# Reordering of the attention tail, feed-forward weight loads and last-tile layer-norm finish in a hand-synchronised attention plus int8-FFN kernel

A Trainium2 kernel in raw Bass for eight cores, reviewed for correctness before it was run.

## The reference

~~~python
import numpy as np
import jax
import jax.numpy as jnp
def _softmax(x, axis=-1):
    return jax.nn.softmax(x, axis=axis)
def _gelu(x):
    return jax.nn.gelu(x, approximate=True)
def _silu(x):
    return jax.nn.silu(x)
def _sigmoid(x):
    return jax.nn.sigmoid(x)
def _layernorm(x, axis=-1, eps=1e-5):
    m = jnp.mean(x, axis=axis, keepdims=True)
    v = jnp.var(x, axis=axis, keepdims=True)
    return (x - m) / jnp.sqrt(v + eps)
def _scatter_add(tgt, idx, src, axis=0):
    return tgt.at[idx].add(src)
def _segment_sum(src, seg, n):
    return jax.ops.segment_sum(src, seg, n)
kernel_name = 'mk_seq_postln_d1_jaxref_2048_e02376'
def setup_inputs(seed: int = 0):
    np.random.seed(seed)
    _w = jnp.asarray
    def _L0_attn_setup():
        import jax, jax.numpy as jnp
        import numpy as np
        D_MODEL = 2048
        NUM_HEADS = 16
        HEAD_DIM = D_MODEL // NUM_HEADS
        LAYER_IDX = 0
        NUM_LAYERS = 13
        REINIT_LAMBDA = 0.8
        def _heads(t, B, S):
            return t.reshape(B, S, NUM_HEADS, HEAD_DIM).transpose(0, 2, 1, 3)
        key = jax.random.key(seed)
        ks = jax.random.split(key, 8)
        B, S = (2, 2048)
        x = jax.random.normal(ks[0], (B, S, D_MODEL), dtype=jnp.float32)
        init = 1.0 / np.sqrt(D_MODEL)
        def w(k):
            return jax.random.uniform(k, (D_MODEL, D_MODEL), dtype=jnp.float32, minval=-init, maxval=init)
        lam_init = REINIT_LAMBDA * ((LAYER_IDX + 1) / NUM_LAYERS)
        return {'x': x, 'q1_w': w(ks[1]), 'k1_w': w(ks[2]), 'q2_w': w(ks[3]), 'k2_w': w(ks[4]), 'v_w': w(ks[5]), 'o_w': w(ks[6]), 'lambda_param': jnp.full((NUM_HEADS,), lam_init, dtype=jnp.float32)}
    _L0_attn_in = _L0_attn_setup()
    def _L0_ffn_setup():
        import jax, jax.numpy as jnp
        import numpy as np
        EPS = 1e-07
        def per_token_quant_int8(x, eps=EPS):
            absmax = jnp.max(jnp.abs(x), axis=-1, keepdims=True)
            scale = jnp.maximum(absmax, eps) / 127.0
            q = jnp.clip(jnp.round(x / scale), -128, 127).astype(jnp.int8)
            return (q, scale)
        key = jax.random.key(seed)
        k1, k2, k3, k4 = jax.random.split(key, 4)
        B, S, IN, OUT = (4, 4096, 2048, 2048)
        x = jax.random.normal(k1, (B, S, IN), dtype=jnp.float32)
        weight = jax.random.randint(k2, (OUT, IN), -127, 128, dtype=jnp.int32).astype(jnp.int8)
        w_scale = jax.random.uniform(k3, (OUT, 1), dtype=jnp.float32) * 0.01 + 0.0001
        bias = jax.random.normal(k4, (OUT,), dtype=jnp.float32)
        return {'x': x, 'weight': weight, 'w_scale': w_scale, 'bias': bias}
    _L0_ffn_in = _L0_ffn_setup()
    _d = {
        "L0_attn_x": _L0_attn_in["x"],
        "L0_attn_q1_w": _L0_attn_in["q1_w"],
        "L0_attn_k1_w": _L0_attn_in["k1_w"],
        "L0_attn_q2_w": _L0_attn_in["q2_w"],
        "L0_attn_k2_w": _L0_attn_in["k2_w"],
        "L0_attn_v_w": _L0_attn_in["v_w"],
        "L0_attn_o_w": _L0_attn_in["o_w"],
        "L0_attn_lambda_param": _L0_attn_in["lambda_param"],
        "L0_ffn_weight": _L0_ffn_in["weight"],
        "L0_ffn_w_scale": _L0_ffn_in["w_scale"],
        "L0_ffn_bias": _L0_ffn_in["bias"],
    }
    _x0 = _d["L0_attn_x"]
    _d["L0_attn_x"] = jax.random.normal(jax.random.fold_in(jax.random.key(seed), 1), (8, 2048, 2048), dtype=_x0.dtype)
    del _x0
    return _d
def reference(L0_attn_x, L0_attn_q1_w, L0_attn_k1_w, L0_attn_q2_w, L0_attn_k2_w, L0_attn_v_w, L0_attn_o_w, L0_attn_lambda_param, L0_ffn_weight, L0_ffn_w_scale, L0_ffn_bias):
    def _L0_attn_ref(x, q1_w, k1_w, q2_w, k2_w, v_w, o_w, lambda_param):
        import jax, jax.numpy as jnp
        import numpy as np
        D_MODEL = 2048
        NUM_HEADS = 16
        HEAD_DIM = D_MODEL // NUM_HEADS
        LAYER_IDX = 0
        NUM_LAYERS = 13
        REINIT_LAMBDA = 0.8
        def _heads(t, B, S):
            return t.reshape(B, S, NUM_HEADS, HEAD_DIM).transpose(0, 2, 1, 3)
        B, S, _ = x.shape
        q1 = _heads(x @ q1_w.T, B, S)
        k1 = _heads(x @ k1_w.T, B, S)
        q2 = _heads(x @ q2_w.T, B, S)
        k2 = _heads(x @ k2_w.T, B, S)
        v = _heads(x @ v_w.T, B, S)
        scale = jnp.sqrt(jnp.float32(HEAD_DIM))
        attn1 = jax.nn.softmax(jnp.einsum('bhqd,bhkd->bhqk', q1, k1) / scale, axis=-1)
        attn2 = jax.nn.softmax(jnp.einsum('bhqd,bhkd->bhqk', q2, k2) / scale, axis=-1)
        lam = lambda_param.reshape(1, NUM_HEADS, 1, 1)
        out = jnp.einsum('bhqk,bhkd->bhqd', attn1 - lam * attn2, v)
        out = out.transpose(0, 2, 1, 3).reshape(B, S, D_MODEL)
        return out @ o_w.T
    def _L0_ffn_ref(x, weight, w_scale, bias):
        import jax, jax.numpy as jnp
        import numpy as np
        EPS = 1e-07
        def per_token_quant_int8(x, eps=EPS):
            absmax = jnp.max(jnp.abs(x), axis=-1, keepdims=True)
            scale = jnp.maximum(absmax, eps) / 127.0
            q = jnp.clip(jnp.round(x / scale), -128, 127).astype(jnp.int8)
            return (q, scale)
        q, in_scale = per_token_quant_int8(x)
        acc = jnp.einsum('bsk,nk->bsn', q, weight, preferred_element_type=jnp.int32)
        out = acc.astype(jnp.float32) * in_scale * w_scale[:, 0] + bias
        return out.astype(jnp.float16)
    x = L0_attn_x
    x = _layernorm(x + _L0_attn_ref(x, L0_attn_q1_w, L0_attn_k1_w, L0_attn_q2_w, L0_attn_k2_w, L0_attn_v_w, L0_attn_o_w, L0_attn_lambda_param), axis=-1)
    x = _layernorm(x + _L0_ffn_ref(x, L0_ffn_weight, L0_ffn_w_scale, L0_ffn_bias), axis=-1)
    return x
~~~

## The kernel before

This version passed the check below.

~~~python
from contextlib import ExitStack
import numpy as np
import concourse.bass as bass
import concourse.mybir as mybir
from concourse.bass_utils import run_bass_kernel_spmd
F32 = mybir.dt.float32
BF16 = mybir.dt.bfloat16
F16 = mybir.dt.float16
I8 = mybir.dt.int8
AX = mybir.AxisListType.X
OP = mybir.AluOpType
AF = mybir.ActivationFunctionType
D = 2048
S = 2048
H = 16
NC_ = 16
NT = 16
NB = 4
NM = 5
GPH = NB * NM
NSTEP = H * NT
WSLOTS = 7
PVLAG = 8
NPC = 4
PCH = NC_ // NPC
NPRE = 3
HC = H - 1
FILL = (3, 12, 9, 0, 3, 12, 12, 12, 3, 12, 12, 12, 3, 12, 12, 12)
TB_MAJOR = (0, H - 1)
INV_SQRT_HD = 1.0 / np.sqrt(128.0)
MAGIC = 12582912.0
LN_EPS = 1e-5
Q_EPS = 1e-7
INV_D = 1.0 / 2048.0
INV127 = 1.0 / 127.0
def group_of(h, grp):
    if h in TB_MAJOR:
        return grp // NM, grp % NM
    return grp % NB, grp // NB
def group_at(h, tb, m):
    return GPH * h + (tb * NM + m if h in TB_MAJOR else m * NB + tb)
def fill_units():
    units, g = [], 0
    for i in range(NPRE):
        for qr in range(4):
            units.append([(i, qr, g, c) for c in range(HC if i == 0 else H)])
            g += 1
    for a, b, n in ((0, 1, 12), (4, 5, HC)):
        units[a], units[b] = units[a][:n] + units[b][:n], units[a][n:] + units[b][n:]
    return [u for grp in units for u in grp]
FUNITS = fill_units()
NFG = 4 * NPRE
FREST = sum(FILL)
FMID = (FREST + len(FUNITS)) // 2
def first_moment(i):
    return i + 1 if i <= NPRE else 2 * i - 1
def first_col(i):
    return 4 if 1 <= i < NPRE else 0
def last_moment(i):
    return i + 5 if i < 2 else min(2 * i + 4, i + NT + 1)
def fill_span(qt):
    return sum(FILL[:qt]), sum(FILL[:qt + 1])
def fill_groups(lo, hi):
    return [u[2] for u in FUNITS[lo:hi] if u[3] == (HC if u[0] == 0 else H) - 1]
def build_program():
    nc = bass.Bass("TRN2", target_bir_lowering=False)
    xt_d = nc.dram_tensor("xT", [NB, 128, NC_ * 512], F32, kind="ExternalInput").ap()
    x_d = nc.dram_tensor("x", [NT, 4, 128, 512], F32, kind="ExternalInput").ap()
    w_d = nc.dram_tensor("wqkv", [H * NM, NPC, 128, PCH * 128], F32, kind="ExternalInput").ap()
    wo_d = nc.dram_tensor("wo", [NC_, 4, 128, 512], F32, kind="ExternalInput").ap()
    wf_d = nc.dram_tensor("wffn", [NC_, 4, 128, 512], I8, kind="ExternalInput").ap()
    wob_d = nc.dram_tensor("wob", [NC_, 4, 128, 512], BF16).ap()
    wsb_d = nc.dram_tensor("wsb", [128, D], F32, kind="ExternalInput").ap()
    bb_d = nc.dram_tensor("bb", [128, D], F32, kind="ExternalInput").ap()
    lam_d = nc.dram_tensor("lam", [128, H], F32, kind="ExternalInput").ap()
    out_d = nc.dram_tensor("out", [S, D], F32, kind="ExternalOutput").ap()
    osc_d = nc.dram_tensor("osc", [NT, 128, HC * 128], BF16).ap()
    with ExitStack() as top:
        E = top.enter_context
        def sems(*names):
            return [E(nc.semaphore(n)) for n in names]
        sLAM, = sems("sLAM")
        sX = [sems(*[f"sX{tb}{p}" for p in range(NPC)]) for tb in range(NB)]
        sW = sems(*[f"sW{i}" for i in range(WSLOTS)])
        sPJ, sEV, sS, sEXP, sST, sD, sPV, sOE, sVT = sems(
            "sPJ", "sEV", "sS", "sEXP", "sST", "sD", "sPV", "sOE", "sVT")
        sDT = sems("sDT0", "sDT1", "sDT2", "sDT3")
        sOW = sems("sOW0", "sOW1")
        sWC, = sems("sWC")
        sWO = sems("sWO0", "sWO1", "sWO2", "sWO3")
        sWF = sems("sWF0", "sWF1", "sWF2", "sWF3")
        sCB, sOC0, sOC1 = sems("sCB", "sOC0", "sOC1")
        sOC = [sOC0, sOC1]
        sPU, sPX, sOF0, sOF1 = sems("sPU", "sPX", "sOF0", "sOF1")
        sOF = [sOF0, sOF1]
        sXI = sems("sXI0", "sXI1", "sXI2", "sXI3")
        sXJ = sems("sXJ0", "sXJ1", "sXJ2", "sXJ3")
        sOS = sems("sOS0", "sOS1", "sOS2", "sOS3")
        sTQ = sems("sTQ0", "sTQ1")
        sA, sF, sZ, sSQ, sQ, sZ2, sVC, sNF, sNL, sNE, sVAR, sSD, sRN, sGC, sFE = sems(
            "sA", "sF", "sZ", "sSQ", "sQ", "sZ2", "sVC", "sNF", "sNL", "sNE", "sVAR", "sSD", "sRN", "sGC", "sFE")
        scale_all = E(nc.sbuf_tensor("scale_all", [128, NT], F32))
        o15 = E(nc.sbuf_tensor("o15", [128, S], BF16))
        xw = E(nc.sbuf_tensor("xw", [128, NC_ * S], BF16))
        psS = [E(nc.psum_tensor("psS0", [128, 1024], F32)), E(nc.psum_tensor("psS1", [128, 1024], F32))]
        psP = E(nc.psum_tensor("psP", [128, 1024], F32))
        psO = E(nc.psum_tensor("psO", [128, 1024], F32))
        blk = E(nc.Block())
        with ExitStack() as pc:
            C = pc.enter_context
            xr1 = C(nc.sbuf_tensor("xr1", [128, D], F32))
            oc1 = C(nc.sbuf_tensor("oc1", [128, HC * 128], BF16))
            st = C(nc.sbuf_tensor("st", [128, 24], F32))
            stp = C(nc.sbuf_tensor("stp", [128, 4 * NPRE], F32))
            mv = C(nc.sbuf_tensor("mv", [128, 4], F32))
            lv = C(nc.sbuf_tensor("lv", [128, 16], F32))
            xr0 = C(nc.sbuf_tensor("xr0", [128, D], F32))
            xr = [xr0, xr1, C(nc.sbuf_tensor("xr2", [128, D], F32))]
            wfa = C(nc.sbuf_tensor("wfa", [128, 4 * D], BF16))
            oc = [C(nc.sbuf_tensor("oc0", [128, HC * 128], BF16)), oc1]
            wfb = C(nc.sbuf_tensor("wfb", [128, (NC_ - 4) * D], BF16))
            xr.append(C(nc.sbuf_tensor("xr3", [128, D], F32)))
            wsb = C(nc.sbuf_tensor("wsb_sb", [128, D], F32))
            bb = C(nc.sbuf_tensor("bb_sb", [128, D], F32))
            qb = C(nc.sbuf_tensor("qb", [128, D], BF16))
            tf = C(nc.sbuf_tensor("tf", [128, 1024], F32))
            qt_ = [C(nc.sbuf_tensor("qT0", [128, NC_, 128], BF16))]
            f16 = C(nc.sbuf_tensor("f16", [128, 1024], F16))
            qt_.append(C(nc.sbuf_tensor("qT1", [128, NC_, 128], BF16)))
            dump = C(nc.sbuf_tensor("dump", [128, 1024], BF16))
        with ExitStack() as pa:
            A = pa.enter_context
            wr = A(nc.sbuf_tensor("wr", [128, WSLOTS * 2048], BF16))
            qk = [A(nc.sbuf_tensor("qk0", [128, 4 * S], BF16))]
            vt = A(nc.sbuf_tensor("vt", [128, 2 * S], BF16))
            vv = [A(nc.sbuf_tensor("vv0", [128, NT, 128], BF16))]
            p1 = A(nc.sbuf_tensor("p1", [128, 4 * S], BF16))
            p2 = A(nc.sbuf_tensor("p2", [128, 3 * S], BF16))
            dt = [A(nc.sbuf_tensor("dt0", [128, NT, 512], BF16)), A(nc.sbuf_tensor("dt1", [128, NT, 512], BF16))]
            qk.append(A(nc.sbuf_tensor("qk1", [128, 4 * S], BF16)))
            vv.append(A(nc.sbuf_tensor("vv1", [128, NT, 128], BF16)))
            ot = A(nc.sbuf_tensor("ot", [128, 1024], BF16))
            lam_sb = A(nc.sbuf_tensor("lam_sb", [128, H], F32))
            neglam = A(nc.sbuf_tensor("neglam", [128, H], F32))
            acc = A(nc.sbuf_tensor("acc", [128, 16], F32))
            ss = A(nc.sbuf_tensor("ss", [128, 4], F32))
            rr = A(nc.sbuf_tensor("rr", [128, 4], F32))
            gg = A(nc.sbuf_tensor("gg", [128, 2], F32))
            def add_fill(ve, g):
                i, qr = g // 4, g % 4
                ve.wait_ge(sPU, g + 1)
                if qr == 0:
                    ve.wait_ge(sXI[i], 16)
                z = xr[i][:, qr * 512:(qr + 1) * 512]
                ve.scalar_tensor_tensor(z, psP[:, (g % 2) * 512:(g % 2) * 512 + 512], 1.0, z, OP.mult, OP.add,
                                        accum_out=stp[:, g:g + 1]).then_inc(sPX, 1)
            banks = [psP[:, 0:512], psP[:, 512:1024], psO[:, 0:512], psO[:, 512:1024],
                     psS[0][:, 0:512], psS[0][:, 512:1024], psS[1][:, 0:512], psS[1][:, 512:1024]]
            def vturned(h):
                return 16 * (NB + h)
            def wcount(i):
                return 16 * (i // WSLOTS + (0 if i % WSLOTS < NM else 1))
            def wf_at(c, lo, hi):
                return wfa[:, c * D + lo:c * D + hi] if c < 4 else wfb[:, (c - 4) * D + lo:(c - 4) * D + hi]
            def dest(h, tb, m):
                if m == 0:
                    return vt[:, (h % 2) * S + tb * 512:(h % 2) * S + (tb + 1) * 512]
                return qk[h % 2][:, (m - 1) * S + tb * 512:(m - 1) * S + (tb + 1) * 512]
            @blk.gpsimd
            def _(g):
                def wload(i):
                    g.dma_start(
                        out=wr[:, (i % WSLOTS) * 2048:(i % WSLOTS + 1) * 2048].rearrange("p (q t) -> p q t", q=NPC),
                        in_=w_d[i].rearrange("q p t -> p q t")).then_inc(sW[i % WSLOTS], 16)
                def xpiece(tb, p):
                    w = PCH * 512
                    g.dma_start(out=xw[:, tb * 8192 + p * w:tb * 8192 + (p + 1) * w],
                                in_=xt_d[tb][:, p * w:(p + 1) * w]).then_inc(sX[tb][p], 16)
                def wpiece(i, p):
                    w = PCH * 128
                    g.dma_start(out=wr[:, i * 2048 + p * w:i * 2048 + (p + 1) * w],
                                in_=w_d[i, p]).then_inc(sX[0][p], 16)
                for n in range(NB * NPC):
                    tb, p = n // NPC, n % NPC
                    if tb >= 1:
                        ob, op = (n - 3) // NPC, (n - 3) % NPC
                        g.wait_ge(sX[ob][op], 16 * (NM + 1) if ob == 0 else 16)
                    xpiece(tb, p)
                    if tb == 0:
                        for i in range(NM):
                            wpiece(i, p)
                wload(5)
                wload(6)
                for i in range(WSLOTS, H * NM):
                    old = i - WSLOTS
                    freed = group_at(old // NM, NB - 1, old % NM) + 1
                    g.wait_ge(sPJ, max(freed, GPH + 2 * old) if old < 2 * WSLOTS else freed)
                    if wcount(i) > 16:
                        g.wait_ge(sW[i % WSLOTS], wcount(i) - 16)
                    wload(i)
                    if i % 4 == 0 and i >= 16:
                        g.dma_start(out=wob_d[i // 4 - 4], in_=wo_d[i // 4 - 4]).then_inc(sWC, 16)
            @blk.sync
            def _(sy):
                sy.dma_start(out=lam_sb[:], in_=lam_d).then_inc(sLAM, 16)
                def vtrans(h, tb, n):
                    sy.wait_ge(sEV, group_at(h, tb + n - 1, 0) + 1)
                    if tb == 0:
                        if h >= 2:
                            sy.wait_ge(sPV, NB * (h - 1))
                        if h >= 1:
                            sy.wait_ge(sVT, vturned(h - 1))
                    sy.dma_start_transpose(out=vv[h % 2][:, 4 * tb:4 * (tb + n), :],
                                           in_=vt[:, (h % 2) * S + tb * 512:(h % 2) * S + (tb + n) * 512]
                                           ).then_inc(sVT, 16)
                def dtrans(s):
                    b, j = s // 4, s % 4
                    sy.wait_ge(sD, s + 1)
                    if b >= 1:
                        sy.wait_ge(sDT[j], 16 * b)
                    if b >= 2:
                        sy.wait_ge(sPV, b - 1)
                    sy.dma_start_transpose(
                        out=dt[b % 2][:, :, j * 128:(j + 1) * 128],
                        in_=p1[:, j * S:(j + 1) * S]).then_inc(sDT[j], 16)
                def owrite(b):
                    h, qb = b // 4, b % 4
                    sy.wait_ge(sOE, b + 1)
                    if b >= 2:
                        sy.wait_ge(sOW[b % 2], 16 * (b // 2))
                    sy.dma_start(
                        out=osc_d[qb * 4:qb * 4 + 4, :, h * 128:(h + 1) * 128].rearrange("j p t -> p j t"),
                        in_=ot[:, (b % 2) * 512:(b % 2) * 512 + 512].rearrange("p (j t) -> p j t", j=4),
                    ).then_inc(sOW[b % 2], 16)
                def vstep(h):
                    return max((group_at(h, NB - 1, 0) - GPH * h + 1) * NC_ // 20, PVLAG - 3)
                for tb in range(NB):
                    vtrans(0, tb, 1)
                for s in range(NSTEP):
                    dtrans(s)
                    if s // NT + 1 < H and s % NT == vstep(s // NT + 1):
                        vtrans(s // NT + 1, 0, NB)
                    if s % 4 == 3 and s >= PVLAG + 1 and (s - PVLAG - 1) // 4 < NB * HC:
                        owrite((s - PVLAG - 1) // 4)
            @blk.tensor
            def _(te):
                def proj_first(tb, p, m):
                    g = tb * NM + m
                    if m == 0:
                        if tb == 0 and p == 0:
                            te.wait_ge(sX[0][1], 16 * (NM + 1))
                        te.wait_ge(sX[tb][p], 16 * (NM + 1) if tb == 0 else 16)
                    if p == 0 and g >= 8:
                        te.wait_ge(sEV, g - 7)
                    for c in range(p * PCH, (p + 1) * PCH):
                        mm = te.matmul(banks[g % 8], wr[:, m * 2048 + c * 128:m * 2048 + (c + 1) * 128],
                                       xw[:, tb * 8192 + c * 512:tb * 8192 + (c + 1) * 512],
                                       start=(c == 0), stop=(c == NC_ - 1))
                    if p == NPC - 1:
                        mm.then_inc(sPJ, 1)
                def proj(h, u):
                    grp, c = u // NC_, u % NC_
                    tb, m = group_of(h, grp)
                    g, i = GPH * h + grp, NM * h + m
                    if c == 0:
                        if tb == 0:
                            te.wait_ge(sW[i % WSLOTS], wcount(i))
                        te.wait_ge(sEV, max(g - 1, GPH))
                    mm = te.matmul(
                        psP[:, (g % 2) * 512:(g % 2) * 512 + 512],
                        wr[:, (i % WSLOTS) * 2048 + c * 128:(i % WSLOTS) * 2048 + (c + 1) * 128],
                        xw[:, tb * 8192 + c * 512:tb * 8192 + (c + 1) * 512],
                        start=(c == 0), stop=(c == NC_ - 1))
                    if c == NC_ - 1:
                        mm.then_inc(sPJ, 1)
                def score(s, j):
                    h, qt = s // NT, s % NT
                    a, half = j // 2, j % 2
                    k = 4 * s + j
                    if qt == 0:
                        te.wait_ge(sEV, group_at(h, NB - 1, 2 * a + 2) + 1)
                    if k >= 2:
                        te.wait_ge(sEXP, k - 1)
                    q = qk[h % 2][:, 2 * a * S + qt * 128:2 * a * S + (qt + 1) * 128]
                    for n in range(2):
                        k0 = (2 * a + 1) * S + half * 1024 + n * 512
                        mm = te.matmul(psS[k % 2][:, n * 512:(n + 1) * 512], q,
                                       qk[h % 2][:, k0:k0 + 512], start=True, stop=True)
                    mm.then_inc(sS, 1)
                def pv(b, kt):
                    h = b // 4
                    if kt == 0:
                        for j in range(4):
                            te.wait_ge(sDT[j], 16 * (b + 1))
                        te.wait_ge(sVT, vturned(h))
                        if b >= 2:
                            te.wait_ge(sOE, b - 1)
                    mm = te.matmul(psO[:, (b % 2) * 512:(b % 2) * 512 + 512],
                                   vv[h % 2][:, kt, :], dt[b % 2][:, kt, :],
                                   start=(kt == 0), stop=(kt == NT - 1))
                    if kt == NT - 1:
                        mm.then_inc(sPV, 1)
                for tb in range(NB):
                    for p in range(NPC):
                        for m in range(NM):
                            proj_first(tb, p, m)
                def fill(n):
                    i, qr, g, c = FUNITS[n]
                    if c == 0:
                        if g % 4 == 0:
                            te.wait_ge(sOF[i % 2], 16 * (i // 2 + 1))
                        te.wait_ge(sEV, GPH * H)
                        if g >= 2:
                            te.wait_ge(sPX, g - 1)
                    if g == 0 and c % 4 == 0:
                        te.wait_ge(sWO[c // 4], 64)
                    if c == HC:
                        te.wait_ge(sOE, NB * HC + 1)
                        lhs = o15[:, i * 128:(i + 1) * 128]
                    else:
                        lhs = oc[i % 2][:, c * 128:(c + 1) * 128]
                    last = c == (HC if i == 0 else H) - 1
                    mm = te.matmul(psP[:, (g % 2) * 512:(g % 2) * 512 + 512], lhs,
                                   xw[:, c * D + qr * 512:c * D + (qr + 1) * 512], start=(c == 0), stop=last)
                    if last:
                        mm.then_inc(sPU, 1)
                for s in range(NSTEP):
                    h, qt = s // NT, s % NT
                    for j in range(4):
                        score(s, j)
                        if h + 1 < H:
                            for u in range(qt * 20 + j * 5, qt * 20 + j * 5 + 5):
                                proj(h + 1, u)
                        else:
                            u0, u1 = fill_span(qt)
                            for u in range(u0 + (u1 - u0) * j // 4, u0 + (u1 - u0) * (j + 1) // 4):
                                fill(u)
                        if s >= PVLAG and (s - PVLAG) % 4 == 0:
                            for kt in range(4 * j, 4 * j + 4):
                                pv((s - PVLAG) // 4, kt)
                for kt in range(NT):
                    pv(NB * H - 2, kt)
                for u in range(FREST, FMID):
                    fill(u)
                for half in range(2):
                    te.wait_ge(sEXP, 4 * NSTEP - 1 + half)
                    te.wait_ge(sOE, NB * HC + 1)
                    for n in range(2):
                        mm = te.matmul(psS[half][:, n * 512:(n + 1) * 512], o15[:, 0:128],
                                       xw[:, HC * D + half * 1024 + n * 512:HC * D + half * 1024 + (n + 1) * 512],
                                       start=True, stop=True)
                    mm.then_inc(sA, 1)
                for u in range(FMID, len(FUNITS)):
                    fill(u)
                for kt in range(NT):
                    pv(NB * H - 1, kt)
            @blk.scalar
            def _(sc):
                def oevac(b):
                    sc.wait_ge(sPV, b + 1)
                    if 2 <= b < NB * HC:
                        sc.wait_ge(sOW[b % 2], 16 * (b // 2))
                    sc.copy(ot[:, (b % 2) * 512:(b % 2) * 512 + 512] if b < NB * HC
                            else o15[:, (b % NB) * 512:(b % NB) * 512 + 512],
                            psO[:, (b % 2) * 512:(b % 2) * 512 + 512]).then_inc(sOE, 1)
                for s in range(NSTEP):
                    for j in range(4):
                        k = 4 * s + j
                        a, half = j // 2, j % 2
                        if j == 0 and s >= 4:
                            sc.wait_ge(sDT[s % 4], 16 * (s // 4))
                        if j == 2 and s >= 3:
                            sc.wait_ge(sD, s - 2)
                        sc.wait_ge(sS, k + 1)
                        base = (s % 4) * S if a == 0 else (s % 3) * S
                        out = (p1 if a == 0 else p2)[:, base + half * 1024:base + half * 1024 + 1024]
                        sc.activation(out, psS[k % 2][:], AF.Exp, scale=INV_SQRT_HD,
                                      accum_out=acc[:, (s % 4) * 4 + j:(s % 4) * 4 + j + 1]).then_inc(sEXP, 1)
                        if j == 1 and s >= PVLAG + 1 and (s - PVLAG - 1) % 4 == 0:
                            oevac((s - PVLAG - 1) // 4)
            @blk.vector
            def _(ve):
                def evac(g):
                    h, grp = g // GPH, g % GPH
                    tb, m = group_of(h, grp)
                    ve.wait_ge(sPJ, g + 1)
                    if tb == 0 and m == 0 and h >= 2:
                        ve.wait_ge(sVT, vturned(h - 2))
                    src = banks[g % 8] if h == 0 else psP[:, (g % 2) * 512:(g % 2) * 512 + 512]
                    ve.tensor_copy(dest(h, tb, m), src).then_inc(sEV, 1)
                def combine(s):
                    h, r = s // NT, s % 2
                    a4 = (s % 4) * 4
                    pa_, pb_ = p1[:, (s % 4) * S:(s % 4 + 1) * S], p2[:, (s % 3) * S:(s % 3 + 1) * S]
                    ve.wait_ge(sEXP, 4 * s + 4)
                    ve.tensor_tensor(ss[:, 2 * r:2 * r + 2], acc[:, a4:a4 + 4:2], acc[:, a4 + 1:a4 + 4:2],
                                     OP.add).then_inc(sST, 1)
                    ve.wait_ge(sST, 4 * s + 1)
                    ve.reciprocal(rr[:, 2 * r:2 * r + 2], ss[:, 2 * r:2 * r + 2]).then_inc(sST, 1)
                    ve.wait_ge(sST, 4 * s + 2)
                    ve.tensor_scalar(gg[:, r:r + 1], rr[:, 2 * r + 1:2 * r + 2], neglam[:, h:h + 1], None,
                                     OP.mult).then_inc(sST, 1)
                    ve.tensor_scalar(pa_, pa_, rr[:, 2 * r:2 * r + 1], None, OP.mult).then_inc(sST, 1)
                    ve.wait_ge(sST, 4 * s + 4)
                    ve.scalar_tensor_tensor(pa_, pb_, gg[:, r:r + 1], pa_, OP.mult, OP.add).then_inc(sD, 1)
                ve.wait_ge(sLAM, 16)
                ve.tensor_scalar(neglam[:], lam_sb[:], -1.0, None, OP.mult)
                for g in range(GPH):
                    evac(g)
                for s in range(NSTEP):
                    h, qt = s // NT, s % NT
                    if s >= 1:
                        combine(s - 1)
                    if h + 1 < H:
                        for grp in range(qt * 20 // NC_, (qt + 1) * 20 // NC_):
                            evac(GPH * (h + 1) + grp)
                    else:
                        for g in fill_groups(*fill_span(qt)):
                            add_fill(ve, g)
                combine(NSTEP - 1)
                for g in fill_groups(FREST, FMID):
                    add_fill(ve, g)
        def moments(e, tick, n, scol, col, late=0):
            e.wait_ge(sSQ, 2 * n)
            m, x2 = mv[:, 0:1], mv[:, 1:2]
            var, r0, t = (lv[:, col + j:col + j + 1] for j in range(3))
            r, nb = lv[:, col + 4:col + 5], lv[:, col + 5:col + 6]
            tick(e.tensor_tensor(mv[:, 2:4], st[:, scol:scol + 2], st[:, scol + 2:scol + 4], OP.add))
            tick(e.tensor_scalar(mv[:, 0:2], mv[:, 2:4], INV_D, None, OP.mult))
            tick(e.tensor_tensor(t, m, m, OP.mult))
            tick(e.tensor_tensor(t, x2, t, OP.subtract))
            if late:
                e.tensor_scalar(var, t, LN_EPS, None, OP.add).then_inc(sVAR, 1)
                e.wait_ge(sSD, late)
                tick(e.reciprocal(r0, lv[:, col + 3:col + 4]))
            else:
                tick(e.tensor_scalar(var, t, LN_EPS, None, OP.add))
                tick(e.tensor_tensor(r0, var, lv[:, 15:16], OP.pow))
            tick(e.tensor_tensor(t, r0, r0, OP.mult))
            tick(e.tensor_tensor(t, t, var, OP.mult))
            tick(e.tensor_scalar(t, t, -0.5, 1.5, OP.mult, OP.add))
            tick(e.tensor_tensor(r, r0, t, OP.mult))
            tick(e.tensor_tensor(t, m, r, OP.mult))
            e.tensor_scalar(nb, t, -1.0, None, OP.mult).then_inc(sRN, 1)
        psA = psS
        psF = [[psP, psO], psS]
        @blk.gpsimd
        def _(g):
            def woload(c):
                g.wait_ge(sPJ, group_at(H - 1, c // 4, NM - 1) + 1)
                g.dma_start(out=xw[:, c * D:(c + 1) * D].rearrange("p (q t) -> p q t", q=4),
                            in_=wob_d[c].rearrange("q p t -> p q t")).then_inc(sWO[c // 4], 16)
            def ocfirst(i):
                b = NB * (HC - 1) + i // 4
                g.wait_ge(sOW[b % 2], 16 * (b // 2 + 1))
                if i >= 2:
                    g.wait_ge(sPU, 4 * (i - 1))
                    g.wait_ge(sOF[i % 2], 16 * (i // 2))
                g.dma_start(out=oc[i % 2][:], in_=osc_d[i]).then_inc(sOF[i % 2], 16)
            def xload(i):
                g.dma_start(out=xr[i % 4][:].rearrange("p (q t) -> p q t", q=4),
                            in_=x_d[i].rearrange("q p t -> p q t")).then_inc(sXI[i % 4], 16)
            def wfload(c):
                g.dma_start(out=wf_at(c, 0, D).rearrange("p (q t) -> p q t", q=4),
                            in_=wf_d[c].rearrange("q p t -> p q t")).then_inc(sWF[c // 4], 16)
            def at_step(h, qt):
                g.wait_ge(sS, 4 * (NT * h + qt))
            g.wait_ge(sPJ, GPH * HC)
            at_step(HC - 1, 1)
            xload(0)
            g.wait_ge(sWC, 16 * NC_)
            for c in range(8):
                at_step(HC - 1, 4 + c)
                woload(c)
            g.wait_ge(sVT, vturned(HC - 1))
            ocfirst(0)
            for c in range(8, 12):
                at_step(HC - 1, 12 + (c - 8) // 2)
                woload(c)
            for c in range(12, 15):
                woload(c)
            at_step(HC, 3)
            woload(15)
            ocfirst(1)
            at_step(HC, 5)
            xload(1)
            at_step(HC, 8)
            ocfirst(2)
            at_step(HC, 9)
            xload(2)
            ocfirst(3)
            at_step(HC, NT)
            g.wait_ge(sVT, vturned(HC))
            g.wait_ge(sPV, NB * HC)
            for c in range(6):
                wfload(c)
            g.wait_ge(sPV, NB * H - 1)
            for c in range(14, 16):
                wfload(c)
            g.wait_ge(sD, NSTEP)
            for c in range(11, 14):
                wfload(c)
            gn = [0]
            def tick(inst):
                gn[0] += 1
                inst.then_inc(sGC, 1)
                g.wait_ge(sGC, gn[0])
            def first(i):
                if 1 <= i < NPRE:
                    g.wait_ge(sPX, 4 * i + 4)
                    tick(g.tensor_tensor(st[:, 4:8:2], stp[:, 4 * i:4 * i + 2], stp[:, 4 * i + 2:4 * i + 4], OP.add))
                moments(g, tick, first_moment(i), first_col(i), 0)
            tick(g.memset(lv[:, 15:16], -0.5))
            first(0)
            for j in range(4):
                g.wait_ge(sDT[j], 16 * NSTEP // 4)
            for c in range(6, 11):
                wfload(c)
            first(1)
            first(2)
            first(3)
            for i in range(NT - 1):
                moments(g, tick, last_moment(i), 8 + 4 * (i % 2), 8)
                if 1 <= i < NT - 3:
                    first(i + 3)
        @blk.sync
        def _(sy):
            def ocload(i):
                if i == 4:
                    sy.wait_ge(sPU, NFG)
                else:
                    sy.wait_ge(sA, 2 * (i - 3))
                if i >= 6:
                    sy.wait_ge(sOC[i % 2], 16 * (i // 2 - 2))
                sy.dma_start(out=oc[i % 2][:], in_=osc_d[i]).then_inc(sOC[i % 2], 16)
            def qtrans(i):
                sy.wait_ge(sQ, 2 * (i + 1))
                if i >= 2:
                    sy.wait_ge(sF, 2 * (i - 1))
                    sy.wait_ge(sTQ[i % 2], 16 * (i // 2))
                sy.dma_start_transpose(out=qt_[i % 2][:], in_=qb[:]).then_inc(sTQ[i % 2], 16)
            def xload(i):
                sy.wait_ge(sOS[i % 4], 32 * (i // 4))
                sy.dma_start(out=xr[i % 4][:].rearrange("p (q t) -> p q t", q=4),
                             in_=x_d[i].rearrange("q p t -> p q t")).then_inc(sXJ[i % 4], 16)
            def store(i):
                for half in range(2):
                    if i == NT - 1 and half == 1:
                        sy.wait_ge(sNE, 1)
                    else:
                        sy.wait_ge(sNL, 2 * i + half + 1)
                    sy.dma_start(out=out_d[i * 128:(i + 1) * 128, half * 1024:(half + 1) * 1024],
                                 in_=xr[i % 4][:, half * 1024:(half + 1) * 1024]).then_inc(sOS[i % 4], 16)
            sy.wait_ge(sOW[0], 16 * NB * HC // 2)
            sy.wait_ge(sOW[1], 16 * NB * HC // 2)
            ocload(4)
            sy.wait_ge(sPV, NB * H)
            sy.dma_start(out=xr[3][:].rearrange("p (q t) -> p q t", q=4),
                         in_=x_d[3].rearrange("q p t -> p q t")).then_inc(sXJ[3], 16)
            sy.dma_start(out=wsb[:], in_=wsb_d).then_inc(sCB, 16)
            sy.dma_start(out=bb[:], in_=bb_d).then_inc(sCB, 16)
            qtrans(0)
            qtrans(1)
            for i in range(NT):
                if i + 2 < NT:
                    qtrans(i + 2)
                store(i)
                if i + 4 < NT:
                    xload(i + 4)
                if i + 5 < NT:
                    ocload(i + 5)
            for r in range(4):
                sy.wait_ge(sOS[r], 32 * NT // 4)
        @blk.tensor
        def _(te):
            def outproj(i):
                if i == NPRE:
                    te.wait_ge(sOF[i % 2], 16 * (i // 2 + 1))
                else:
                    te.wait_ge(sOC[i % 2], 16 * (i // 2 - 1))
                te.wait_ge(sOE, NB * HC + 1 + i // 4)
                for half in range(2):
                    te.wait_ge(sZ, 2 * (i - NPRE) + half + 1)
                    for c in range(NC_):
                        lhs = (o15[:, i * 128:(i + 1) * 128] if c == HC else
                               oc[i % 2][:, c * 128:(c + 1) * 128])
                        for n in range(2):
                            mm = te.matmul(
                                psA[half][:, n * 512:(n + 1) * 512], lhs,
                                xw[:, c * D + half * 1024 + n * 512:c * D + half * 1024 + (n + 1) * 512],
                                start=(c == 0), stop=(c == NC_ - 1))
                    mm.then_inc(sA, 1)
            def product(i, half, c, n):
                return te.matmul(
                    psF[i == NT - 2][half][:, n * 512:(n + 1) * 512],
                    qt_[i % 2][:, c, :],
                    wf_at(c, half * 1024 + n * 512, half * 1024 + (n + 1) * 512),
                    start=(c == 0), stop=(c == NC_ - 1))
            def ffn(i):
                te.wait_ge(sTQ[i % 2], 16 * (i // 2 + 1))
                for half in range(2):
                    if i == 0:
                        te.wait_ge(sPX, NFG)
                        te.wait_ge(sOE, NB * H)
                    elif i == NT - 2:
                        te.wait_ge(sZ, 2 * (NT - NPRE + 1))
                    elif i == NT - 1:
                        te.wait_ge(sFE, 2 * (i - 2) + half + 1)
                    else:
                        te.wait_ge(sFE, 2 * (i - 1) + half + 1)
                    if i == NT - 1 and half == 1:
                        for n in range(2):
                            for c in range(NC_):
                                mm = product(i, half, c, n)
                            mm.then_inc(sF, 1)
                        continue
                    for c in range(NC_):
                        if i == 0 and half == 0 and c % 4 == 0:
                            te.wait_ge(sWF[c // 4], 64)
                        for n in range(2):
                            mm = product(i, half, c, n)
                    mm.then_inc(sF, 1)
            outproj(NPRE)
            outproj(NPRE + 1)
            for i in range(NT):
                ffn(i)
                if i >= 2 and i + NPRE < NT:
                    outproj(i + NPRE)
        @blk.scalar
        def _(sc):
            nsq = [0]
            def squares(i, lo, hi, col):
                nsq[0] += 1
                if nsq[0] >= 2:
                    sc.wait_ge(sSQ, nsq[0] - 1)
                sc.activation(dump[:, 0:hi - lo], xr[i % 4][:, lo:hi], AF.Square,
                              accum_out=st[:, col:col + 1]).then_inc(sSQ, 1)
            def normalise(i, half, n, col, sem):
                sc.wait_ge(sRN, n)
                y = xr[i % 4][:, half * 1024:(half + 1) * 1024]
                sc.activation(y, y, AF.Identity, scale=lv[:, col + 4:col + 5],
                              bias=lv[:, col + 5:col + 6]).then_inc(sem, 1)
            def first_norm(i):
                for half in range(2):
                    if 1 <= i < NPRE:
                        sc.wait_ge(sPX, 4 * i + 2 * half + 2)
                    else:
                        sc.wait_ge(sZ, 2 * (i if i == 0 else i - NPRE + 1) + half + 1)
                    squares(i, half * 1024, (half + 1) * 1024, first_col(i) + 2 * half + 1)
                for half in range(2):
                    normalise(i, half, first_moment(i), 0, sNF)
            def last_squares(i, k, lo, hi):
                sc.wait_ge(sZ2, 2 * i + k + 1)
                squares(i, lo, hi, 8 + 4 * (i % 2) + 2 * k + 1)
            first_norm(0)
            for b in range(NB * H - 2, NB * H):
                sc.wait_ge(sPV, b + 1)
                sc.copy(o15[:, (b % NB) * 512:(b % NB + 1) * 512],
                        psO[:, (b % 2) * 512:(b % 2 + 1) * 512]).then_inc(sOE, 1)
            first_norm(1)
            first_norm(2)
            first_norm(3)
            for i in range(NT - 1):
                last_squares(i, 0, 0, 1024)
                last_squares(i, 1, 1024, 2048)
                if i == NT - 2:
                    last_squares(NT - 1, 0, 0, 1024)
                normalise(i, 0, last_moment(i), 8, sNL)
                normalise(i, 1, last_moment(i), 8, sNL)
                if 1 <= i < NT - 3:
                    first_norm(i + 3)
            last_squares(NT - 1, 1, 1024, 1536)
            last_squares(NT - 1, 2, 1536, 2048)
            sc.wait_ge(sVAR, 1)
            sc.activation(lv[:, 11:12], lv[:, 8:9], AF.Sqrt).then_inc(sSD, 1)
            normalise(NT - 1, 0, 2 * NT, 8, sNL)
        @blk.vector
        def _(ve):
            vn = [0]
            def tick(inst):
                vn[0] += 1
                inst.then_inc(sVC, 1)
            def fence():
                ve.wait_ge(sVC, vn[0])
            def settle(inst):
                tick(inst)
                fence()
            def add_x(i, half):
                k = 2 * (i if i == 0 else i - NPRE + 1) + half
                ve.wait_ge(sA, k + 1)
                if half == 0:
                    if i == 0:
                        ve.wait_ge(sPX, 4)
                    elif i == NPRE:
                        ve.wait_ge(sXJ[i], 16)
                    else:
                        ve.wait_ge(sXJ[i % 4], 16 * (i // 4 + (1 if i % 4 == NPRE else 0)))
                z = xr[i % 4][:, half * 1024:(half + 1) * 1024]
                ve.scalar_tensor_tensor(z, psA[half][:], 1.0, z, OP.mult, OP.add,
                                        accum_out=st[:, 2 * half:2 * half + 1]).then_inc(sZ, 1)
            def quantise(i):
                y = xr[i % 4][:]
                am, inv = lv[:, 6:7], lv[:, 7:8]
                ve.wait_ge(sNF, 2 * i + 2)
                tick(ve.tensor_reduce(am, y, AX, OP.max, apply_absolute_value=True))
                fence()
                tick(ve.tensor_scalar(scale_all[:, i:i + 1], am, Q_EPS, INV127, OP.max, OP.mult))
                fence()
                tick(ve.reciprocal(inv, scale_all[:, i:i + 1]))
                fence()
                if i >= 1:
                    ve.wait_ge(sTQ[(i - 1) % 2], 16 * ((i - 1) // 2 + 1))
                for half in range(2):
                    hs = slice(half * 1024, (half + 1) * 1024)
                    tick(ve.tensor_scalar(tf[:], xr[i % 4][:, hs], inv, MAGIC, OP.mult, OP.add))
                    fence()
                    ve.tensor_scalar(qb[:, hs], tf[:], MAGIC, None, OP.subtract).then_inc(sQ, 1)
                    ve.wait_ge(sQ, 2 * i + half + 1)
            def add_ffn(i, k, lo, hi):
                z, w = xr[i % 4][:, lo:hi], hi - lo
                c = 8 + 4 * (i % 2) + 2 * k
                if i >= 2:
                    ve.wait_ge(sNL, 2 * (i - 1))
                ve.wait_ge(sF, 2 * i + k + 1)
                ve.scalar_tensor_tensor(tf[:, 0:w], psF[i == NT - 2][lo // 1024][:, lo % 1024:lo % 1024 + w],
                                        scale_all[:, i:i + 1], wsb[:, lo:hi], OP.mult, OP.mult).then_inc(sFE, 1)
                ve.wait_ge(sFE, 2 * i + k + 1)
                tick(ve.tensor_tensor(f16[:, 0:w], tf[:, 0:w], bb[:, lo:hi], OP.add))
                fence()
                ve.scalar_tensor_tensor(z, f16[:, 0:w], 1.0, z, OP.mult, OP.add,
                                        accum_out=st[:, c:c + 1]).then_inc(sZ2, 1)
                ve.wait_ge(sZ2, 2 * i + k + 1)
            add_x(0, 0)
            add_x(0, 1)
            for grp in fill_groups(FMID, len(FUNITS)):
                add_fill(ve, grp)
            quantise(0)
            quantise(1)
            add_x(NPRE, 0)
            add_x(NPRE, 1)
            quantise(2)
            ve.wait_ge(sCB, 32)
            for i in range(NT):
                if i == NT - 3:
                    quantise(NT - 1)
                add_ffn(i, 0, 0, 1024)
                if i < NT - 1:
                    add_ffn(i, 1, 1024, 2048)
                if i == 0:
                    quantise(3)
                if 2 <= i < NT - 3:
                    quantise(i + 2)
                if 1 <= i < NT - 3:
                    add_x(i + 3, 0)
                    add_x(i + 3, 1)
            add_ffn(NT - 1, 1, 1024, 1536)
            add_ffn(NT - 1, 2, 1536, 2048)
            ve.wait_ge(sSQ, 4 * NT + 1)
            settle(ve.tensor_tensor(st[:, 14:16], st[:, 14:16], st[:, 16:18], OP.add))
            moments(ve, settle, 2 * NT, 12, 8, 1)
            ve.wait_ge(sRN, 2 * NT)
            y = xr[(NT - 1) % 4][:, 1024:2048]
            ve.tensor_scalar(y, y, lv[:, 12:13], lv[:, 13:14], OP.mult, OP.add).then_inc(sNE, 1)
    return nc
_NC_CACHE = None
def kernel(L0_attn_x, L0_attn_q1_w, L0_attn_k1_w, L0_attn_q2_w, L0_attn_k2_w,
           L0_attn_v_w, L0_attn_o_w, L0_attn_lambda_param,
           L0_ffn_weight, L0_ffn_w_scale, L0_ffn_bias):
    global _NC_CACHE
    B = L0_attn_x.shape[0]
    def head_major(w):
        wt = np.ascontiguousarray(np.asarray(w).T)
        return wt.reshape(16, 128, 16, 128).transpose(2, 1, 0, 3)
    parts = [head_major(w) for w in (L0_attn_v_w, L0_attn_q1_w, L0_attn_k1_w,
                                     L0_attn_q2_w, L0_attn_k2_w)]
    wqkv = np.stack(parts, axis=1).reshape(16 * 5, 128, 4, 4 * 128)
    wqkv = np.ascontiguousarray(wqkv.transpose(0, 2, 1, 3))
    def quarters(a):
        return np.ascontiguousarray(a.reshape(16, 128, 4, 512).transpose(0, 2, 1, 3))
    wo = quarters(np.asarray(L0_attn_o_w).T)
    wffn = quarters(np.asarray(L0_ffn_weight).T)
    wsb = np.ascontiguousarray(np.broadcast_to(
        np.asarray(L0_ffn_w_scale)[:, 0][None, :], (128, 2048)))
    bb = np.ascontiguousarray(np.broadcast_to(
        np.asarray(L0_ffn_bias)[None, :], (128, 2048)))
    lam = np.ascontiguousarray(np.broadcast_to(
        np.asarray(L0_attn_lambda_param)[None, :], (128, 16)))
    if _NC_CACHE is None:
        _NC_CACHE = build_program()
    nc = _NC_CACHE
    in_maps = []
    for b in range(B):
        xb = np.ascontiguousarray(np.asarray(L0_attn_x[b]))
        xt = xb.T.reshape(16, 128, 4, 512).transpose(2, 1, 0, 3)
        in_maps.append({
            "xT": np.ascontiguousarray(xt).reshape(4, 128, 16 * 512),
            "x": quarters(xb),
            "wqkv": wqkv, "wo": wo, "wffn": wffn,
            "wsb": wsb, "bb": bb, "lam": lam,
        })
    res = run_bass_kernel_spmd(nc, in_maps, core_ids=list(range(8)))
    out = np.stack([np.asarray(r["out"]) for r in res.results], axis=0)
    return out.astype(np.float32)
~~~

## The change

The change spreads the GpSimd loads over the last head's steps and moves all sixteen FFN weight loads behind one set of waits, interleaved with the first layer-norm moments. `add_x(NPRE, ...)` now comes before `quantise(1)`, so the next output projection is released sooner. At the end, tile 15 is finished before tile 14's normalisation: its late moments get their own scratch in `stp` and their own semaphores `sRE` and `sNH`, and the last two stores swap order.

~~~diff
--- before.py
+++ after.py
@@ -96,10 +96,10 @@
         sXI = sems("sXI0", "sXI1", "sXI2", "sXI3")
         sXJ = sems("sXJ0", "sXJ1", "sXJ2", "sXJ3")
         sOS = sems("sOS0", "sOS1", "sOS2", "sOS3")
         sTQ = sems("sTQ0", "sTQ1")
-        sA, sF, sZ, sSQ, sQ, sZ2, sVC, sNF, sNL, sNE, sVAR, sSD, sRN, sGC, sFE = sems(
-            "sA", "sF", "sZ", "sSQ", "sQ", "sZ2", "sVC", "sNF", "sNL", "sNE", "sVAR", "sSD", "sRN", "sGC", "sFE")
+        sA, sF, sZ, sSQ, sQ, sZ2, sVC, sNF, sNL, sNE, sNH, sVAR, sSD, sRE, sRN, sGC, sFE = sems(
+            "sA", "sF", "sZ", "sSQ", "sQ", "sZ2", "sVC", "sNF", "sNL", "sNE", "sNH", "sVAR", "sSD", "sRE", "sRN", "sGC", "sFE")
         scale_all = E(nc.sbuf_tensor("scale_all", [128, NT], F32))
         o15 = E(nc.sbuf_tensor("o15", [128, S], BF16))
         xw = E(nc.sbuf_tensor("xw", [128, NC_ * S], BF16))
         psS = [E(nc.psum_tensor("psS0", [128, 1024], F32)), E(nc.psum_tensor("psS1", [128, 1024], F32))]
@@ -421,28 +421,28 @@
                 for g in fill_groups(FREST, FMID):
                     add_fill(ve, g)
         def moments(e, tick, n, scol, col, late=0):
             e.wait_ge(sSQ, 2 * n)
-            m, x2 = mv[:, 0:1], mv[:, 1:2]
-            var, r0, t = (lv[:, col + j:col + j + 1] for j in range(3))
-            r, nb = lv[:, col + 4:col + 5], lv[:, col + 5:col + 6]
-            tick(e.tensor_tensor(mv[:, 2:4], st[:, scol:scol + 2], st[:, scol + 2:scol + 4], OP.add))
-            tick(e.tensor_scalar(mv[:, 0:2], mv[:, 2:4], INV_D, None, OP.mult))
+            mx, lx = (stp[:, 0:4], stp[:, 4:10]) if late else (mv[:], lv[:, col:col + 6])
+            m, x2 = mx[:, 0:1], mx[:, 1:2]
+            var, r0, t, sd, r, nb = (lx[:, j:j + 1] for j in range(6))
+            tick(e.tensor_tensor(mx[:, 2:4], st[:, scol:scol + 2], st[:, scol + 2:scol + 4], OP.add))
+            tick(e.tensor_scalar(mx[:, 0:2], mx[:, 2:4], INV_D, None, OP.mult))
             tick(e.tensor_tensor(t, m, m, OP.mult))
             tick(e.tensor_tensor(t, x2, t, OP.subtract))
             if late:
                 e.tensor_scalar(var, t, LN_EPS, None, OP.add).then_inc(sVAR, 1)
                 e.wait_ge(sSD, late)
-                tick(e.reciprocal(r0, lv[:, col + 3:col + 4]))
+                tick(e.reciprocal(r0, sd))
             else:
                 tick(e.tensor_scalar(var, t, LN_EPS, None, OP.add))
                 tick(e.tensor_tensor(r0, var, lv[:, 15:16], OP.pow))
             tick(e.tensor_tensor(t, r0, r0, OP.mult))
             tick(e.tensor_tensor(t, t, var, OP.mult))
             tick(e.tensor_scalar(t, t, -0.5, 1.5, OP.mult, OP.add))
             tick(e.tensor_tensor(r, r0, t, OP.mult))
             tick(e.tensor_tensor(t, m, r, OP.mult))
-            e.tensor_scalar(nb, t, -1.0, None, OP.mult).then_inc(sRN, 1)
+            e.tensor_scalar(nb, t, -1.0, None, OP.mult).then_inc(sRE if late else sRN, 1)
         psA = psS
         psF = [[psP, psO], psS]
         @blk.gpsimd
         def _(g):
@@ -476,31 +476,20 @@
             ocfirst(0)
             for c in range(8, 12):
                 at_step(HC - 1, 12 + (c - 8) // 2)
                 woload(c)
-            for c in range(12, 15):
+            for c in range(12, 16):
+                at_step(HC, (c - 12) * 3 // 4)
                 woload(c)
-            at_step(HC, 3)
-            woload(15)
+            at_step(HC, 4)
             ocfirst(1)
-            at_step(HC, 5)
+            at_step(HC, 7)
             xload(1)
-            at_step(HC, 8)
+            at_step(HC, 10)
             ocfirst(2)
-            at_step(HC, 9)
+            at_step(HC, 12)
             xload(2)
             ocfirst(3)
-            at_step(HC, NT)
-            g.wait_ge(sVT, vturned(HC))
-            g.wait_ge(sPV, NB * HC)
-            for c in range(6):
-                wfload(c)
-            g.wait_ge(sPV, NB * H - 1)
-            for c in range(14, 16):
-                wfload(c)
-            g.wait_ge(sD, NSTEP)
-            for c in range(11, 14):
-                wfload(c)
             gn = [0]
             def tick(inst):
                 gn[0] += 1
                 inst.then_inc(sGC, 1)
@@ -510,14 +499,20 @@
                     g.wait_ge(sPX, 4 * i + 4)
                     tick(g.tensor_tensor(st[:, 4:8:2], stp[:, 4 * i:4 * i + 2], stp[:, 4 * i + 2:4 * i + 4], OP.add))
                 moments(g, tick, first_moment(i), first_col(i), 0)
             tick(g.memset(lv[:, 15:16], -0.5))
-            first(0)
             for j in range(4):
                 g.wait_ge(sDT[j], 16 * NSTEP // 4)
-            for c in range(6, 11):
+            g.wait_ge(sVT, vturned(HC))
+            g.wait_ge(sPV, NB * H - 1)
+            for c in range(4):
+                wfload(c)
+            first(0)
+            for c in range(4, 8):
                 wfload(c)
             first(1)
+            for c in range(8, NC_):
+                wfload(c)
             first(2)
             first(3)
             for i in range(NT - 1):
                 moments(g, tick, last_moment(i), 8 + 4 * (i % 2), 8)
@@ -544,10 +539,10 @@
                 sy.dma_start(out=xr[i % 4][:].rearrange("p (q t) -> p q t", q=4),
                              in_=x_d[i].rearrange("q p t -> p q t")).then_inc(sXJ[i % 4], 16)
             def store(i):
                 for half in range(2):
-                    if i == NT - 1 and half == 1:
-                        sy.wait_ge(sNE, 1)
+                    if i == NT - 1:
+                        sy.wait_ge(sNE if half else sNH, 1)
                     else:
                         sy.wait_ge(sNL, 2 * i + half + 1)
                     sy.dma_start(out=out_d[i * 128:(i + 1) * 128, half * 1024:(half + 1) * 1024],
                                  in_=xr[i % 4][:, half * 1024:(half + 1) * 1024]).then_inc(sOS[i % 4], 16)
@@ -563,9 +558,9 @@
             qtrans(1)
             for i in range(NT):
                 if i + 2 < NT:
                     qtrans(i + 2)
-                store(i)
+                store(i if i < NT - 2 else 2 * NT - 3 - i)
                 if i + 4 < NT:
                     xload(i + 4)
                 if i + 5 < NT:
                     ocload(i + 5)
@@ -664,17 +659,19 @@
                 last_squares(i, 0, 0, 1024)
                 last_squares(i, 1, 1024, 2048)
                 if i == NT - 2:
                     last_squares(NT - 1, 0, 0, 1024)
+                    last_squares(NT - 1, 1, 1024, 1536)
+                    last_squares(NT - 1, 2, 1536, 2048)
+                    sc.wait_ge(sVAR, 1)
+                    sc.activation(stp[:, 7:8], stp[:, 4:5], AF.Sqrt).then_inc(sSD, 1)
+                    sc.wait_ge(sRE, 1)
+                    y = xr[(NT - 1) % 4][:, 0:1024]
+                    sc.activation(y, y, AF.Identity, scale=stp[:, 8:9], bias=stp[:, 9:10]).then_inc(sNH, 1)
                 normalise(i, 0, last_moment(i), 8, sNL)
                 normalise(i, 1, last_moment(i), 8, sNL)
                 if 1 <= i < NT - 3:
                     first_norm(i + 3)
-            last_squares(NT - 1, 1, 1024, 1536)
-            last_squares(NT - 1, 2, 1536, 2048)
-            sc.wait_ge(sVAR, 1)
-            sc.activation(lv[:, 11:12], lv[:, 8:9], AF.Sqrt).then_inc(sSD, 1)
-            normalise(NT - 1, 0, 2 * NT, 8, sNL)
         @blk.vector
         def _(ve):
             vn = [0]
             def tick(inst):
@@ -718,9 +715,9 @@
                     ve.wait_ge(sQ, 2 * i + half + 1)
             def add_ffn(i, k, lo, hi):
                 z, w = xr[i % 4][:, lo:hi], hi - lo
                 c = 8 + 4 * (i % 2) + 2 * k
-                if i >= 2:
+                if 2 <= i:
                     ve.wait_ge(sNL, 2 * (i - 1))
                 ve.wait_ge(sF, 2 * i + k + 1)
                 ve.scalar_tensor_tensor(tf[:, 0:w], psF[i == NT - 2][lo // 1024][:, lo % 1024:lo % 1024 + w],
                                         scale_all[:, i:i + 1], wsb[:, lo:hi], OP.mult, OP.mult).then_inc(sFE, 1)
@@ -734,11 +731,11 @@
             add_x(0, 1)
             for grp in fill_groups(FMID, len(FUNITS)):
                 add_fill(ve, grp)
             quantise(0)
-            quantise(1)
             add_x(NPRE, 0)
             add_x(NPRE, 1)
+            quantise(1)
             quantise(2)
             ve.wait_ge(sCB, 32)
             for i in range(NT):
                 if i == NT - 3:
@@ -757,11 +754,11 @@
             add_ffn(NT - 1, 2, 1536, 2048)
             ve.wait_ge(sSQ, 4 * NT + 1)
             settle(ve.tensor_tensor(st[:, 14:16], st[:, 14:16], st[:, 16:18], OP.add))
             moments(ve, settle, 2 * NT, 12, 8, 1)
-            ve.wait_ge(sRN, 2 * NT)
+            ve.wait_ge(sRE, 1)
             y = xr[(NT - 1) % 4][:, 1024:2048]
-            ve.tensor_scalar(y, y, lv[:, 12:13], lv[:, 13:14], OP.mult, OP.add).then_inc(sNE, 1)
+            ve.tensor_scalar(y, y, stp[:, 8:9], stp[:, 9:10], OP.mult, OP.add).then_inc(sNE, 1)
     return nc
 _NC_CACHE = None
 def kernel(L0_attn_x, L0_attn_q1_w, L0_attn_k1_w, L0_attn_q2_w, L0_attn_k2_w,
            L0_attn_v_w, L0_attn_o_w, L0_attn_lambda_param,
~~~

## The check

The check is the build for the chip, then a run in the instruction-level simulator with its race detector on. The run must end, and the outputs must be finite and agree with the reference within bounds. The ways it can end:

A. it passes
B. a data race: two accesses to the same memory (SBUF, PSUM or DRAM) that nothing orders, a PSUM bank conflict among them
C. a semaphore race: a wait that different increments can meet, or an increment or clear that is not ordered with a wait and can change what the wait sees
D. deadlock or hang: instructions wait on each other for ever, whether the build finds the cycle, the simulator stops, or the run times out
E. NaN or inf turns up in an output or on the way
F. wrong values: finite, but they differ from the reference by more than the check allows
G. a read of memory that was never written or still holds another tile's data, or an access out of bounds
H. the build refuses the kernel: no space, an operand or instruction that the hardware rules do not allow, or a check of the builder such as low-precision accumulation
I. the chip stops the program with an error

## The review, before the run

**FFN weights over attention buffers (most at stake).** Phase C tensors reuse phase A addresses. By byte offsets, `wfa` lies on `qk0`. `wfb` covers the end of `vt`, then `vv0`, `p1`, `p2` and most of `dt0`. The old direct waits `at_step(HC, NT)` and `sD >= NSTEP` are gone.
- `qk0`: its last readers are head 14's scores. `at_step(HC, 12)` already waits for `sS` 1008, past head 14's 960.
- `vt`: `sVT >= vturned(15)` = 304 is the full total, 4·16 + 15·16.
- `vv0` and `dt0`: last read by pv 59 and pv 62. `sPV >= 63` covers both.
- `p1`: all four `sDT[j] >= 1024` mean every transpose has landed.
- `p2`: `dtrans(255)` waits for `sD` 256, so `sDT` carries it. Loads 4 to 15 also follow `first(0)`, whose `sSQ` comes through ACT and `sZ` from a DVE instruction after `combine(255)`.

**Do the earlier waits block `first(0)` for ever?** `sPV` 63 needs pv 62, which needs `sOE` 61. ACT's step loop gives 62. `combine(255)` and all transposes precede any wait on `sRN`. Loads 8 to 15 follow `first(1)`, which needs `sPX` 8 and ACT's squares after pv 63. PE issues pv 63 before `outproj(3)` and `ffn(0)`, so there is no cycle.

**Fill against the loads.** The cumulative `FILL` is 3, 15, 24, 24, 27, 39, 51, 63, and so on.
- The first unit with c = 12 is number 24, in step 4. `woload(15)` waits only for step 2.
- Tile 1 begins at unit 60 (step 7). `ocfirst(1)` waits for step 4.
- Group 4 ends at unit 90 (step 11). `xload(1)` waits for step 7.
- Tile 2 begins at unit 124 (step 14). `ocfirst(2)` waits for step 10 and `sPU` 4.
- `xload(2)` is issued before `ocfirst(3)` blocks on `sPU` 8.

**`add_x(3)` before `quantise(1)`.** It overwrites `st` columns 0 and 2. GpSimd's read of them for tile 0 is finished, because `quantise(0)` waits `sNF` 2, which follows `sRN` 1. Tiles 1 and 2 use columns 4 to 7. `sA` 3 and `sXJ[3]` do not depend on `quantise(1)`. The xr3 load precedes `qtrans` on sync, and of DVE's semaphores `outproj(3)` waits only for `sZ` 1 and 2.

**Late moments.** GpSimd may still be in moment 31 with `mv`, `lv[8:14]` and `st[8:12]`. DVE now uses `stp[0:10]` and `st[12:18]`, which are disjoint. `stp` has 12 columns. Its last GpSimd reader, `first(2)`, is ordered before through `sRN` and `sNF`. Every scratch column is written before it is read. `var` reaches ACT by `sVAR`, `sd` returns by `sSD`, and `r` is fenced before `nb` raises `sRE`.

**Counts.**
- `sSQ` ends at 65: 62 through tile 14, then three. Moment 31 waits 62 and DVE waits 65.
- `sZ2` and `sF` end at 33.
- `sRN` ends at 31, now from GpSimd only. `normalise(14)` waits 31.
- `sNL` ends at 30. `store(14)` waits 29 and 30, and `add_ffn(15)` waits 28.
- `sNH`, `sNE` and `sRE` are raised once each and waited at 1.

**Tail deadlock.** ACT holds back tile 14's normalisation until `sRE`. DVE's path to `sRE` needs `sNL` 28 (tile 13), `sF` 33, `sSQ` 65 and `sSD`. None of these depends on `normalise(14)`. Sync maps 14 to 15 and 15 to 14, so each tile is stored once and every `sOS` ends at 128.

**In-place halves.** ACT rewrites columns 0–1023 and DVE 1024–2047 of `xr[3]`, both after all three squares. The stores wait on `sNH` and `sNE`.

**Build and numerics.** Slicing an access pattern again is already done elsewhere. Dtypes and PSUM use are unchanged, and the late formula is the same one on other columns.

The least trusted place is the `wfb` overlay on `p2`, where a direct wait became an indirect one. Two independent chains close it.

A 87%, B 5%, C 1%, D 3%, E 0.5%, F 1.5%, G 0.5%, H 1%, I 0.5%

Forecast: A

## The result

The version passed the check. It also gave the right result on a Trainium2 chip.

## An earlier try

An earlier version of this change deadlocked:

~~~text
DeadlockException: Deadlock detected!
simulate(): machine quiescent with 5 timeline(s) still parked — deadlock:
  core 0 I-11444: parked on SemWait { wait: SyncWait { sync_type: semaphore, id: 143, ant_name: Some("sWO3"), wait_mode: sem_ge_imm, wait_value: Some(64), wait_reg: None }, receive_overhead_ns: 12 }
  core 0 I-14501: parked on SemWait { wait: SyncWait { sync_type: semaphore, id: 126, ant_name: Some("sS"), wait_mode: sem_ge_imm, wait_value: Some(979), wait_reg: None }, receive_overhead_ns: 4 }
  core 0 I-1535: parked on SemWait { wait: SyncWait { sync_type: semaphore, id: 129, ant_name: Some("sD"), wait_mode: sem_ge_imm, wait_value: Some(245), wait_reg: None }, receive_overhead_ns: 0 }
  core 0 I-17476: parked on SemWait { wait: SyncWait { sync_type: semaphore, id: 151, ant_name: Some("sPU"), wait_mode: sem_ge_imm, wait_value: Some(1), wait_reg: None }, receive_overhead_ns: 11 }
  core 0 I-17664: parked on SemWait { wait: SyncWait { sync_type: semaphore, id: 126, ant_name: Some("sS"), wait_mode: sem_ge_imm, wait_value: Some(984), wait_reg: None }, receive_overhead_ns: 8 }
  Core 0: PE waits for PL, PL waits for PE.
[cut]
~~~

From that version to this one:

~~~diff
--- before.py
+++ after.py
@@ -477,14 +477,12 @@
             for c in range(8, 12):
                 at_step(HC - 1, 12 + (c - 8) // 2)
                 woload(c)
-            for c in range(12, 15):
-                at_step(HC, c - 12)
+            for c in range(12, 16):
+                at_step(HC, (c - 12) * 3 // 4)
                 woload(c)
             at_step(HC, 4)
             ocfirst(1)
-            at_step(HC, 6)
-            woload(15)
-            at_step(HC, 8)
+            at_step(HC, 7)
             xload(1)
             at_step(HC, 10)
             ocfirst(2)
~~~

## Which parts matter

Each of these was run through the same check:

- the change without its part at lines 480 to 520 (from `for c in range(12, 15):`) of the kernel before: passed the check
- the change without its part at lines 668 to 676 (from `normalise(i, 0, last_moment(i), 8, sNL)`) of the kernel before: deadlocked ("DeadlockException: Deadlock detected! / simulate(): machine quiescent with 5 timeline(s) still parked — deadlock: /   core 0 I-18636: parked on SemWait { wait: SyncWait { sync_type: semaphore, id: 179, ant_name: Some("sNH"), wait_mode: sem_ge_imm, wait_value: Some(1), wait_reg: None }, receive_overhead_ns: 0 }")
- the change without its part at lines 722 to 763 (from `if i >= 2:`) of the kernel before: deadlocked ("DeadlockException: Deadlock detected! / simulate(): machine quiescent with 5 timeline(s) still parked — deadlock: /   core 0 I-18638: parked on SemWait { wait: SyncWait { sync_type: semaphore, id: 178, ant_name: Some("sNE"), wait_mode: sem_ge_imm, wait_value: Some(1), wait_reg: None }, receive_overhead_ns: 0 }")

## Why

**The load of `wo` against the fill on PE.** The earlier try decides this place. PE asks for the last quarter of `wo` in `fill`, with `te.wait_ge(sWO[c // 4], 64)` at c = 12 of group 0. `FUNITS` puts twelve units of group 0 first, then twelve of group 1, so this is unit 24. The running sums of `FILL` are 3, 15, 24, 24, 27, so unit 24 falls in step 4 of the last head (s = 244). Its span of three units is split over j, and unit 24 comes after `score(s, 1)`. By then PE has issued 4·244 + 2 = 978 scores.

In the earlier try, `woload(15)` stood behind `at_step(HC, 6)`, which waits for `sS` 4·(240 + 6) = 984. PE stood in step 4 waiting for `sWO3` 64, with only tiles 12 to 14 (48) loaded. GpSimd stood before `woload(15)` waiting for scores that PE issues in step 5. Each held what the other needed.

The rest of the report agrees. ACT waits for `sS` 979, DVE waits for `sPU` 1 in `add_fill`, and sync waits for `sD` 245.

Now `at_step(HC, (c - 12) * 3 // 4)` gives steps 0, 0, 1, 2. `woload(15)` needs `sS` 968, which PE reaches before unit 24. By the same count, a gate at step 4 (976) would still work and one at step 5 (980) would hang (not run).

**The rest of the GpSimd order.** The version without the part at lines 480 to 520 also passed, so the new order is not needed for the right result. In the new order, the removed `sD` wait is covered indirectly. `dtrans(255)` waits for `sD` 256, and GpSimd waits for `sDT[j]` 16·256/4 = 1024 before any `wfload`. That orders `p2` and `p1`. `sPV` 63 covers `vv0` and `dt0`. Loads 0 to 3 go to `wfa`, over `qk0`, and do not need that order. Dropping the `sDT` loop would leave loads 6 and 7, the first to reach `p1`, unordered with the last block's transposes (not run).

**The late moments.** ACT now does tile 15's squares before it normalises tile 14. `sSQ` can therefore reach 65 while GpSimd is still in moment 31. Under the old order this could not happen, because ACT first waited for `sRN` 31. So `mv` and `lv[:, 8:14]` could no longer serve both engines. `(stp[:, 0:4], stp[:, 4:10]) if late` separates them, and `sRE if late else sRN` keeps `sRN` with one producer. Keeping the old scratch would leave two engines writing the same columns (not run).

**Producers and consumers of the new semaphores.** Two runs show that the parts belong together.
- Without the ACT part (668 to 676), nothing raises `sNH`. Sync, at the first half of `store(15)`, waits for it for ever.
- Without the DVE part (722 to 763), the old `ve.wait_ge(sRN, 2 * NT)` asks for 32. `sRN` ends at 31: sixteen first moments and fifteen last ones. `sNE`, which comes after that wait, is never raised. Sync parks there, two instruction numbers past the `sNH` wait of the other run, so `sNH` had been met.

**No cycle at the tail.** ACT waits for `sVAR` and `sRE` before `normalise(14)`. DVE reaches them after `add_ffn(15)`, whose wait is `sNL` 2·14 = 28. Tiles 0 to 13 supply that in earlier trips of ACT's loop. A wait for 30 would need tile 14 and close a cycle (not run).

**Not settled.** No run leaves out the scratch change or the store swap alone. The move of `quantise(1)` lies in the same part as the `sRE` wait, so no run tests it separately. Its safety rests on the code: `quantise(0)` still waits for `sNF` 2 before `add_x(3)` overwrites `st` columns 0 and 2.

## On a chip

A simulator pass covers the engine and DMA timing it models; for other timings on a chip, the order must come from the code's semaphores and from whatever order an engine itself keeps. The skill's DMA page adds that two DMA-transpose streams in flight together can silently corrupt both outputs; here the code issues `dma_start_transpose` only from sync. The chip run shown gave the right result.

## The review in hindsight

The forecast was right. The deciding step was "The first unit with c = 12 is number 24, in step 4. `woload(15)` waits only for step 2." The earlier try deadlocked with PE at the wait of unit 24, because the load stood behind the gate at step 6.

The counts "`sRN` ends at 31, now from GpSimd only" and "`sNH`, `sNE` and `sRE` are raised once each and waited at 1" are what the two deadlocked part-removal runs turn on.

The choice of "The least trusted place is the `wfb` overlay on `p2`" is a judgement that the result does not contradict. The version without the new GpSimd order restores the direct wait, so it does not test that overlay. The one known failure of this change was the gate of `woload(15)` against the fill. The review gave that gate one line, with the right steps, and did not say where the limit lies: by the count above, step 4 would work and step 5 would not (not run).

## What to carry to other kernels

When a load is gated by the progress of an engine that itself waits for that load, count both in the same unit: the value the gate needs, and the value the consumer has produced when it blocks. Here that was 984 against 978 in the try that hung, and 968 against 978 in the one that passed. When a completion moves to a new semaphore, recount the final value of the old one and change every waiter with it; the run without the ACT part and the run without the DVE part both hung.
